# Top-2 routing split into an early and a late part, early tensor-engine warm-up, and reordered start-up work on the vector and pool engines

A Trainium2 kernel in raw Bass, reviewed for correctness before it was run.

## The reference

~~~python
import numpy as np
import jax
import jax.numpy as jnp
def _softmax(x, axis=-1):
    return jax.nn.softmax(x, axis=axis)
def _gelu(x):
    return jax.nn.gelu(x, approximate=True)
def _silu(x):
    return jax.nn.silu(x)
def _sigmoid(x):
    return jax.nn.sigmoid(x)
def _layernorm(x, axis=-1, eps=1e-05):
    m = jnp.mean(x, axis=axis, keepdims=True)
    v = jnp.var(x, axis=axis, keepdims=True)
    return (x - m) / jnp.sqrt(v + eps)
def _scatter_add(tgt, idx, src, axis=0):
    return tgt.at[idx].add(src)
def _segment_sum(src, seg, n):
    return jax.ops.segment_sum(src, seg, n)
kernel_name = 'mk_flamingo_gated_d1_seqx_r4_dd8f09'
def setup_inputs(seed: int=0):
    np.random.seed(seed)
    _w = jnp.asarray
    def _rec_inputs():
        import jax
        import jax.numpy as jnp
        _rk = jax.random.key(seed)
        x = 7.22e-05 + 1 * jax.random.normal(jax.random.fold_in(_rk, 1), (8, 256, 256), jnp.float32)
        _lenS = 256 - jax.random.randint(jax.random.fold_in(_rk, 7), (8,), 0, max(1, 256 // 4) + 1, jnp.int32)
        _lenS2 = 120 - jax.random.randint(jax.random.fold_in(_rk, 8), (8,), 0, max(1, 120 // 4) + 1, jnp.int32)
        _ctx_1024P = jax.random.normal(jax.random.fold_in(_rk, 11), (8, 16, 256), jnp.float32)
        _ctx_1024c = jax.random.dirichlet(jax.random.fold_in(_rk, 511), 0.3 * jnp.ones((16,), jnp.float32), (8, 120))
        _ctx_1024t = jnp.einsum('bsk,bkd->bsd', _ctx_1024c, _ctx_1024P)
        _ctx_1024t = _ctx_1024t * jax.lax.rsqrt(jnp.mean(jnp.square(_ctx_1024t)) + 1e-12) * 0.953939
        ctx_1024 = 4.13588e-05 + 0.999923 * (_ctx_1024t + 0.3 * jax.random.normal(jax.random.fold_in(_rk, 611), (8, 120, 256), jnp.float32))
        _g = jax.random.normal(jax.random.fold_in(_rk, 9001), (2, 1), jnp.float32)
        _g = jnp.sign(_g) * jnp.maximum(jnp.abs(_g), 1.0) + (_g == 0) * 1.0
        g_xattn = _g[0]
        g_ffn = _g[1]
        return (x, ctx_1024, g_xattn, g_ffn)
    x, ctx_1024, g_xattn, g_ffn = _rec_inputs()
    def _L0_xattn_setup():
        import jax, jax.numpy as jnp
        import numpy as np
        Q_HEADS, KV_HEADS, DIMS = (16, 4, 256)
        HEAD_DIM = DIMS // Q_HEADS
        GROUPS = Q_HEADS // KV_HEADS
        ROPE_BASE = 10000.0
        def rope(x):
            s, d = (x.shape[-2], x.shape[-1])
            inv_freq = 1.0 / ROPE_BASE ** (jnp.arange(0, d, 2, dtype=jnp.float32) / d)
            ang = jnp.arange(s, dtype=jnp.float32)[:, None] * inv_freq[None, :]
            cos, sin = (jnp.cos(ang), jnp.sin(ang))
            x1, x2 = (x[..., 0::2], x[..., 1::2])
            out = jnp.stack([x1 * cos - x2 * sin, x1 * sin + x2 * cos], axis=-1)
            return out.reshape(x.shape).astype(x.dtype)
        key = jax.random.key(seed)
        k1, k2, k3, k4, k5, k6 = jax.random.split(key, 6)
        B, S, E = (4, 512, 256)
        q = jax.random.normal(k1, (B, S, E), dtype=jnp.float32)
        kv = jax.random.normal(k2, (B, S, E), dtype=jnp.float32)
        sc = 1.0 / np.sqrt(E)
        Wq = jax.random.normal(k3, (E, Q_HEADS, HEAD_DIM), dtype=jnp.float32) * sc
        Wk = jax.random.normal(k4, (E, KV_HEADS, HEAD_DIM), dtype=jnp.float32) * sc
        Wv = jax.random.normal(k5, (E, KV_HEADS, HEAD_DIM), dtype=jnp.float32) * sc
        Wo = jax.random.normal(k6, (HEAD_DIM, E), dtype=jnp.float32) / np.sqrt(HEAD_DIM)
        return {'q': q, 'kv': kv, 'Wq': Wq, 'Wk': Wk, 'Wv': Wv, 'Wo': Wo}
    _L0_xattn_all = _L0_xattn_setup()
    _L0_xattn_in = {k: v for k, v in _L0_xattn_all.items() if k in ('Wq', 'Wk', 'Wv', 'Wo')}
    del _L0_xattn_all
    def _L0_ffn_setup():
        import jax, jax.numpy as jnp
        import numpy as np
        TOP_K = 2
        key = jax.random.key(seed)
        k1, k2, k3, k4 = jax.random.split(key, 4)
        B, S, H, I, E = (2, 512, 256, 1024, 8)
        return {'hidden_states': jax.random.normal(k1, (B, S, H), jnp.float32), 'gate_w': jax.random.normal(k2, (E, H), jnp.float32) * 0.02, 'gate_up_proj': jax.random.normal(k3, (E, 2 * I, H), jnp.float32) * 0.02, 'down_proj': jax.random.normal(k4, (E, H, I), jnp.float32) * 0.02}
    _L0_ffn_all = _L0_ffn_setup()
    _L0_ffn_in = {k: v for k, v in _L0_ffn_all.items() if k in ('gate_w', 'gate_up_proj', 'down_proj')}
    del _L0_ffn_all
    return {'x': x, 'ctx_1024': ctx_1024, 'g_xattn': g_xattn, 'g_ffn': g_ffn, 'L0_xattn_Wq': _L0_xattn_in['Wq'], 'L0_xattn_Wk': _L0_xattn_in['Wk'], 'L0_xattn_Wv': _L0_xattn_in['Wv'], 'L0_xattn_Wo': _L0_xattn_in['Wo'], 'L0_ffn_gate_w': _L0_ffn_in['gate_w'], 'L0_ffn_gate_up_proj': _L0_ffn_in['gate_up_proj'], 'L0_ffn_down_proj': _L0_ffn_in['down_proj']}
def reference(x, ctx_1024, g_xattn, g_ffn, L0_xattn_Wq, L0_xattn_Wk, L0_xattn_Wv, L0_xattn_Wo, L0_ffn_gate_w, L0_ffn_gate_up_proj, L0_ffn_down_proj):
    import jax
    import jax.numpy as jnp
    def _L0_xattn_ref(q, kv, Wq, Wk, Wv, Wo):
        import jax, jax.numpy as jnp
        import numpy as np
        Q_HEADS, KV_HEADS, DIMS = (16, 4, 256)
        HEAD_DIM = DIMS // Q_HEADS
        GROUPS = Q_HEADS // KV_HEADS
        ROPE_BASE = 10000.0
        def rope(x):
            s, d = (x.shape[-2], x.shape[-1])
            inv_freq = 1.0 / ROPE_BASE ** (jnp.arange(0, d, 2, dtype=jnp.float32) / d)
            ang = jnp.arange(s, dtype=jnp.float32)[:, None] * inv_freq[None, :]
            cos, sin = (jnp.cos(ang), jnp.sin(ang))
            x1, x2 = (x[..., 0::2], x[..., 1::2])
            out = jnp.stack([x1 * cos - x2 * sin, x1 * sin + x2 * cos], axis=-1)
            return out.reshape(x.shape).astype(x.dtype)
        B, S, E = q.shape
        qh = jnp.einsum('bse,ehd->bshd', q, Wq)
        kh = jnp.einsum('bse,ehd->bshd', kv, Wk)
        vh = jnp.einsum('bse,ehd->bshd', kv, Wv)
        qh = qh.reshape(B, S, KV_HEADS, GROUPS, HEAD_DIM).transpose(0, 3, 2, 1, 4)
        kh = kh.transpose(0, 2, 1, 3)
        vh = vh.transpose(0, 2, 1, 3)
        qh = rope(qh)
        kh = rope(kh)
        scores = jnp.einsum('bghsd,bhad->bhsa', qh, kh)
        attn = jax.nn.softmax(scores / HEAD_DIM ** 0.5, axis=-1)
        out = jnp.einsum('bhsa,bhad->bhsd', attn, vh)
        out = out.mean(axis=1)
        return out @ Wo
    def _L0_ffn_ref(hidden_states, gate_w, gate_up_proj, down_proj):
        import jax, jax.numpy as jnp
        import numpy as np
        TOP_K = 2
        B, S, H = hidden_states.shape
        E = gate_w.shape[0]
        x = hidden_states.reshape(-1, H)
        T = x.shape[0]
        probs = jax.nn.softmax(x @ gate_w.T, axis=-1)
        w, idx = jax.lax.top_k(probs, TOP_K)
        w = w / jnp.sum(w, axis=-1, keepdims=True)
        combine = jnp.zeros((T, E), x.dtype).at[jnp.arange(T)[:, None], idx].add(w)
        def step(acc, inputs):
            gup, dn, ce = inputs
            g, u = jnp.split(x @ gup.T, 2, axis=-1)
            acc = acc + ce[:, None] * (jax.nn.silu(g) * u @ dn.T)
            return (acc, None)
        out, _ = jax.lax.scan(step, jnp.zeros_like(x), (gate_up_proj, down_proj, combine.T))
        return out.reshape(B, S, H)
    x = x + jnp.tanh(g_xattn[0]) * _L0_xattn_ref(_layernorm(x, axis=-1), ctx_1024, L0_xattn_Wq, L0_xattn_Wk, L0_xattn_Wv, L0_xattn_Wo)
    x = x + jnp.tanh(g_ffn[0]) * _L0_ffn_ref(_layernorm(x, axis=-1), L0_ffn_gate_w, L0_ffn_gate_up_proj, L0_ffn_down_proj)
    return x
_drawn_inputs = setup_inputs
def setup_inputs(seed=0):
    import zlib
    import numpy as np
    out = dict(_drawn_inputs(seed))
    spreads = {}
    factors = {'L0_ffn_gate_w': 8.211}
    for name, (base, spread) in spreads.items():
        noise = np.random.default_rng([zlib.crc32(name.encode()), seed]).standard_normal(out[name].shape)
        drawn = base * np.exp(spread * noise) if base else spread * noise
        out[name] = jnp.asarray(drawn.astype(out[name].dtype))
    for name, factor in factors.items():
        out[name] = (out[name] * factor).astype(out[name].dtype)
    return out
~~~

## The kernel before

This version passed the check below.

Parts that the change does not touch are left out, as marked.

~~~python
from contextlib import ExitStack
import numpy as np
import concourse.bass as bass
from concourse import mybir
F32 = mybir.dt.float32
F32R = mybir.dt.float32r
BF16 = mybir.dt.bfloat16
I32 = mybir.dt.int32
ALU = mybir.AluOpType
ACT = mybir.ActivationFunctionType
AX = mybir.AxisListType
P = 128
B, S, D = 8, 256, 256
A = 120
KVH, GROUPS, HD = 4, 4, 16
E, I = 8, 1024
T = B * S
NT = T // P
TB = S // P
KC = D // P
HR = 2 * HD
EPS = 1e-5
NBLK = (2 * T + E * (P - 1)) // P
NCOL = NBLK + 3
FULL = 2 * T // P
XW = D + E
PAIRS = (FULL - 1) // 2
HALF = I // 2
JH = HALF // P
GU = KC * 2 * I
DN = (I // P) * D
RING = 4
CODES = 8 * (E - 2) + 7
PIECE = GU // 2
assert DN == PIECE
CONSTS = {}
# ... lines 37 to 44 left out
NCONST = _const_columns()
KPART = 2 * KC * P + KC * KVH * HD + KC * E + 2
NSMALL = KPART + KC * GROUPS * P
def build_program(nc, x_d, ctx_d, small_d, wo_d, gu_d, dn_d, const_d, out_d):
    xn2_d = nc.dram_tensor("xn2_scratch", (T + P, XW), F32, kind="Internal").ap()
    ctx = ExitStack()
    with ctx:
        def sb(name, shape, dt=F32):
            return ctx.enter_context(nc.sbuf_tensor(name, shape, dt))
        def sem(name):
            return ctx.enter_context(nc.semaphore(name))
# ... lines 56 to 134 left out
        bank = [ctx.enter_context(nc.psum_tensor(f"bank{i}", [P, 512], F32)) for i in range(8)]
# ... lines 136 to 182 left out
        def _(sp):
            HB = 4 * A
# ... lines 185 to 187 left out
            sp.dma_start(x[:, 0:TB, :], x_v[:, 0:TB, :]).then_inc(x_in[0], 16)
            sp.dma_start(const[:, :], const_d).then_inc(const_in, 16)
            sp.dma_start(raw_wq, small_d[:, KPART:NSMALL].rearrange("p (c g n) -> p c g n", c=KC, g=GROUPS))\
              .then_inc(wq_in, 16)
# ... lines 192 to 195 left out
            def load_piece(q):
                e, p = divmod(q, 3)
                if e >= 1:
                    sp.wait_ge(w_lo, q - 2)
                src = gu_d[e][:, p * PIECE:(p + 1) * PIECE] if p < 2 else dn_d[e]
                sp.dma_start(wraw[:, p * PIECE:(p + 1) * PIECE], src).then_inc(w_in[p], 16)
            for q in range(3):
                load_piece(q)
# ... lines 204 to 210 left out
                sp.wait_ge(x2_ready, TB * (b + 1))
                sp.dma_start(out_v[:, TB * b:TB * b + TB, :], x[:, TB * b:TB * b + TB, :]).then_inc(out_init, 16)
                sp.wait_ge(xn2_ready, TB * (b + 1))
                sp.dma_start(xn2_v[:, TB * b:TB * b + TB, :], xn2[:, :, :]).then_inc(xn2_out, 16)
                if 1 <= b <= 3:
                    load_piece(b + 2)
            sp.wait_ge(wdense_ready, 1)
            sp.dma_start(xn2_d[0:T, D:XW].rearrange("(t p) e -> p t e", p=P), wdense[:, :, :]).then_inc(wdense_out, 16)
            for q in range(6, 3 * E):
                load_piece(q)
            sp.wait_ge(out_init, 16 * B)
            sp.wait_ge(zero_out, 16)
            sp.wait_ge(all_landed, 1)
        @block.gpsimd
        def _(pool):
            nc.gpsimd.memset(zrow, 0.0).then_inc(zrow_ready, 1)
            nc.gpsimd.memset(ones_bf[:, :], 1.0).then_inc(pool_step, 1)
            nc.gpsimd.memset(expo[:, :], -0.5).then_inc(zrow_ready, 1)
            pool.sem_inc(y_free, RING)
            def split_low(e, p):
                pool.wait_ge(w_hi, 3 * e + (p + 1))
                where = e & 1
                nc.gpsimd.tensor_tensor(piece_of(where, 1, p), wraw[:, p * PIECE:(p + 1) * PIECE],
                                        piece_of(where, 0, p), ALU.subtract).then_inc(w_lo, 1)
            n_step = [1]
            def rsqrt(done, b, var, out, sig):
                pool.wait_ge(done, TB * (b + 1))
                n_step[0] += 1
                tmp = vareps[:, n_step[0] % 2, :]
                nc.gpsimd.tensor_scalar(tmp, var[:, TB * b:TB * b + TB, 1], EPS, None, ALU.add).then_inc(pool_step, 1)
                pool.wait_ge(pool_step, n_step[0])
                nc.gpsimd.tensor_tensor(out[:, TB * b:TB * b + TB], tmp, expo[:, 0:1].broadcast_to([P, TB]),
                                        ALU.pow).then_inc(sig, 1)
                pool.wait_ge(sig, b + 1)
            def spread_keys(b):
# ... lines 246 to 248 left out
                mask = c("headmask").rearrange("p (h a) -> p h a", h=KVH)
                nc.gpsimd.tensor_tensor(kbd[:, b % 2, :, :],
                                        krot[:, b, :].rearrange("p (o a) -> p o a", o=1).broadcast_to([P, KVH, A]),
                                        mask, ALU.mult).then_inc(kbd_ready, 1)
            pool.wait_ge(zrow_ready, 2)
            rsqrt(moments1, 0, mv, rstd, rstd_ready)
            pool.wait_ge(const_in, 16)
            spread_keys(0)
            rsqrt(moments1, 1, mv, rstd, rstd_ready)
# ... lines 258 to 271 left out
            for m in range(8):
                t, k = NT - 4 + m // 2, m % 2
                nc.gpsimd.tensor_scalar(oh_pool[:, m, :], c("iota"), slot_f[:, 1, k * NT + t:k * NT + t + 1], None,
                                        ALU.is_equal).then_inc(onehot_pool, 1)
            def gather(g, r):
                nc.gpsimd.tensor_copy(idx_g[:, :], idx[:, bass.ds(g, 1)]).then_inc(idx_g_ready, 1)
                pool.wait_ge(idx_g_ready, g + 1)
                pool.sem_inc(index_settled, 1)
                nc.gpsimd.indirect_dma_start(
                    out=xg_flat[:, r * XW:(r + 1) * XW], out_offset=None, in_=xn2_d,
                    in_offset=bass.IndirectOffsetOnAxis(ap=idx_g[:, :], axis=0)).then_inc(x_gathered, 16)
            def scatter(n, r):
                pool.wait_ge(y_out, n + 1)
                nc.gpsimd.tensor_copy(idx_s[:, :], idx[:, bass.ds(n, 1)]).then_inc(idx_s_ready, 1)
                pool.wait_ge(idx_s_ready, n + 1)
                pool.sem_inc(index_settled, 1)
                nc.gpsimd.indirect_dma_start(
                    out=out_d, out_offset=bass.IndirectOffsetOnAxis(ap=idx_s[:, :], axis=0),
                    in_=y[:, r, :], in_offset=None, compute_op=ALU.add).then_inc(y_added, 16)
            def middle_piece(s):
                v = pool.value_load(tab[0:1, 1, bass.ds(s, 1)], min_val=0, max_val=CODES)
# ... lines 293 to 321 left out
            SURE = (FULL - 1) // RING
# ... lines 323 to 331 left out
            ROUNDS = (NBLK - 1) // RING
            with pool.Fori(SURE, ROUNDS) as i:
                steps_while_used(i * RING + 1, 0, RING)
            steps_while_used(ROUNDS * RING + 1, 0, NBLK - 1 - ROUNDS * RING)
            last = pool.value_load(last_block[0:1, 0:1], min_val=FULL - 1, max_val=NBLK - 1)
            scatter(last, 0)
            pool.wait_ge(x_gathered, 16 * (last + RING))
            pool.wait_ge(y_added, 16 * (last + 1))
            pool.sem_inc(all_landed, 1)
        @block.scalar
        def _(act):
            act.wait_ge(wkv_in, 16)
            nc.scalar.activation(tg[:, :], gates, ACT.Tanh).then_inc(tanh_ready, 1)
            def split_high(e, p):
                act.wait_ge(w_in[p], (e + 1) * 16)
                where = e & 1
                nc.scalar.activation(piece_of(where, 0, p), wraw[:, p * PIECE:(p + 1) * PIECE],
                                     ACT.Copy).then_inc(w_hi, 1)
            def copy_xnT(b):
                act.wait_ge(xnT_psum, b + 1)
                if b >= 1:
                    act.wait_ge(q_psum, b)
                nc.scalar.activation(xnT[:, :, :].rearrange("p c s -> p (c s)"), bank[0][:, :],
                                     ACT.Copy).then_inc(xnT_ready, 1)
            def exponentials(b, j):
                act.wait_ge(negmax_ready, TB * b + j + 1)
                if b >= 1:
                    act.wait_ge(pT_psum, 2 * b)
                for hh in range(KVH):
                    nc.scalar.activation(probs[:, j, hh, :], bank[2 + j][:, hh * A:(hh + 1) * A], ACT.Exp,
                                         bias=negmax[:, j, hh:hh + 1], scale=HD ** -0.5,
                                         accum_out=den[:, j, hh:hh + 1]).then_inc(exp_done, 1)
            copy_xnT(0)
            for t in range(B + 2):
                if t + 1 < B and t >= 1:
                    copy_xnT(t + 1)
                if t < B:
                    exponentials(t, 0)
                if 1 <= t <= B:
                    b = t - 1
                    act.wait_ge(o_psum, b + 1)
                    if b >= 1:
                        act.wait_ge(att_psum, b)
                    nc.scalar.activation(oT[:, :], bank[6][0:HD, 0:S], ACT.Copy).then_inc(oT_ready, 1)
                if t < B:
                    exponentials(t, 1)
                if t == 0:
                    copy_xnT(1)
                if t >= 2:
                    b = t - 2
                    act.wait_ge(xn2T_psum, b + 1)
                    if b >= 1:
                        act.wait_ge(lg_psum, b)
                    else:
                        act.wait_ge(zero_out, 16)
                        act.wait_ge(zero_xn2, 16)
# ... lines 388 to 390 left out
                if t == 0:
                    act.wait_ge(v_psum, 1)
                    nc.scalar.activation(v[:, :], bank[7][0:A, :], ACT.Copy).then_inc(v_ready, 1)
                if t < B:
                    act.wait_ge(pT_psum, 2 * t + 1)
                    if t >= 1:
                        act.wait_ge(o_psum, t)
                    nc.scalar.activation(probsT[:, 0:2, :].rearrange("a h s -> a (h s)"), bank[4][0:A, :],
                                         ACT.Copy).then_inc(pT_act, 1)
                    act.wait_ge(pT_psum, 2 * t + 2)
                    nc.scalar.activation(probsT[:, 2:4, :].rearrange("a h s -> a (h s)"), bank[5][0:A, :],
                                         ACT.Copy).then_inc(pT_dve, 1)
                if 1 <= t <= 4:
                    split_high(*divmod(t - 1, 3))
            split_high(1, 1)
            act.wait_ge(shifted, 1)
            nc.scalar.activation(rexp[:, :, :], rb[:, :, :], ACT.Exp).then_inc(rexp_ready, 1)
            split_high(1, 2)
            act.wait_ge(oh_block, 1)
            oh = rcmp.rearrange("p (k t s) -> p k t s", k=2, t=NT)
            t0 = CONSTS["token1"][0]
            for t in range(NT):
                nc.scalar.activation(marked[:, :, t, :], oh[:, :, t, :], ACT.Copy,
                                     scale=const[:, t0 + t:t0 + t + 1]).then_inc(marked_ready, 1)
            def stage(s):
                act.wait_ge(x_gathered, 16 * (s + 1))
                nc.scalar.activation(weights[:, bass.ds((s & 7) * E, E)],
                                     xg_flat[:, bass.ds((s & (RING - 1)) * XW + D, E)], ACT.Copy)\
                  .then_inc(weights_kept, 1)
                nc.scalar.activation(xs[:, :], xg_flat[:, bass.ds((s & (RING - 1)) * XW, D)],
                                     ACT.Copy).then_inc(x_staged, 1)
            def x_high(s, par):
# ... lines 423 to 458 left out
            stage(1)
            step(0, 0, first=True)
            act.wait_ge(tables_ready, 1)
            with act.Fori(0, PAIRS) as i:
# ... lines 463 to 474 left out
            h_high(last, 1)
        @block.tensor
        def _(pe):
            wka_v, wkb_v, wv_v, gw_v = (w.rearrange("p (c n) -> p c n", c=KC) for w in (wka, wkb, wv, gw))
            def project_keys(g):
                pe.wait_ge(ctx_in[g], 16)
                for n, w in enumerate((wka_v, wkb_v)):
                    for k in range(KC):
                        mm = nc.tensor.matmul(bank[2 + 2 * g + n][:, 0:4 * A], w[:, k, :],
                                              ctxT[:, k, 4 * A * g:4 * A * (g + 1)], start=(k == 0), stop=(k == KC - 1))
                mm.then_inc(k_psum, 1)
            def project_values():
                for b in range(B):
                    for k in range(KC):
                        mm = nc.tensor.matmul(bank[7][0:A, b * 64:(b + 1) * 64], ctxT[:, k, b * A:(b + 1) * A],
                                              wv_v[:, k, :], start=(k == 0), stop=(k == KC - 1))
                mm.then_inc(v_psum, 1)
            pe.wait_ge(wkv_in, 16)
            project_keys(0)
            pe.wait_ge(const_in, 16)
            def transpose_xn(b):
                pe.wait_ge(xn_ready, TB * (b + 1))
                if b >= 4:
                    pe.wait_ge(xn2T_ready, b - 3)
                for j in range(TB):
                    for k in range(KC):
                        mm = nc.tensor.transpose(bank[0][:, k * S + j * P:k * S + (j + 1) * P],
                                                 xn[:, b % 2, j, k * P:(k + 1) * P], ident)
                mm.then_inc(xnT_psum, 1)
            def project_q(b):
                pe.wait_ge(xnT_ready, b + 1)
                if b >= 1:
                    pe.wait_ge(qrot_ready, b)
                for k in range(KC):
                    mm = nc.tensor.matmul(bank[1][:, 0:S], raw_wq[:, k, 0, :], xnT[:, k, :],
                                          start=(k == 0), stop=(k == KC - 1))
                mm.then_inc(q_psum, 1)
            def stay_warm(n):
                for _ in range(n):
                    nc.tensor.matmul(bank[3][:, :], ident, const[:, 0:512], start=True, stop=True)
            transpose_xn(0)
            pe.wait_ge(wq_summed, 1)
            project_q(0)
            for t in range(B + 3):
                if t < B:
# ... lines 520 to 523 left out
                    for j in range(TB):
                        nc.tensor.matmul(bank[2 + j][:, 0:KVH * A], qrot[:, j * P:(j + 1) * P],
                                         kbd[:, t % 2, :, :].rearrange("p h a -> p (h a)"),
                                         start=True, stop=True).then_inc(s_psum, 1)
                if t == 0:
                    project_keys(1)
# ... lines 530 to 535 left out
                if 1 <= t <= B:
# ... lines 537 to 540 left out
                    if b >= 3:
                        pe.wait_ge(lg_ready, b - 2)
                    for hh in range(KVH):
                        mm = nc.tensor.matmul(bank[6][0:HD, 0:S], v[:, b * 64 + hh * HD:b * 64 + (hh + 1) * HD],
# ... lines 545 to 548 left out
                if 1 <= t <= B:
# ... lines 550 to 555 left out
                    for j in range(TB):
                        mm = nc.tensor.matmul(bank[7][:, j * D:(j + 1) * D], oT[:, j * P:(j + 1) * P], wo[:, :],
                                              start=True, stop=True)
                    mm.then_inc(att_psum, 1)
                if t == B + 1:
# ... lines 561 to 563 left out
                if t >= 3:
                    b = t - 3
                    pe.wait_ge(xn2T_ready, b + 1)
                    if b >= 1:
                        pe.wait_ge(lg_ready, b)
                    for j in range(TB):
                        for k in range(KC):
                            mm = nc.tensor.matmul(bank[6][:, S + j * E:S + (j + 1) * E],
                                                  xn2T[:, k, j * P:(j + 1) * P], gw_v[:, k, :],
                                                  start=(k == 0), stop=(k == KC - 1))
                    mm.then_inc(lg_psum, 1)
                if 2 <= t < B + 2:
# ... lines 576 to 579 left out
                    for j in range(TB):
                        for k in range(KC):
                            mm = nc.tensor.transpose(bank[0][:, k * S + j * P:k * S + (j + 1) * P],
                                                     xn2[:, j, k * P:(k + 1) * P], ident)
                    mm.then_inc(xn2T_psum, 1)
                if t < B:
                    pe.wait_ge(probs_ready, TB * (t + 1))
                    if t == 0:
                        pe.wait_ge(krot_ready, 2)
                    else:
                        pe.wait_ge(pT_act, t)
                        pe.wait_ge(pT_dve, t)
                    for g in range(2):
                        for hh in range(2):
                            for j in range(TB):
                                mm = nc.tensor.transpose(bank[4 + g][0:A, hh * S + j * P:hh * S + (j + 1) * P],
                                                         probs[:, j, 2 * g + hh, :], ident)
                        mm.then_inc(pT_psum, 1)
            stay_warm(4)
            pe.wait_ge(chosen_ready, 4)
            pe.wait_ge(pool_step, 1)
            flat = chosen[:, :, :].rearrange("p t e -> p (t e)")
            nc.tensor.matmul(bank[0][:, 0:(NT + 1) * E], before_bf[:, :], flat, start=True, stop=False)
            for t in range(NT):
                n = NT - t
                mm = nc.tensor.matmul(bank[0][:, (t + 1) * E:(NT + 1) * E], ones_bf[:, :],
                                      chosen[:, t:t + 1, :].broadcast_to([P, n, E]), start=False, stop=(t == NT - 1))
            mm.then_inc(rank_psum, 1)
            stay_warm(6)
            for m in range(2 * NT):
                t, k = m // 2, m % 2
                pe.wait_ge(marked_ready, t + 1)
                if t < NT - 4:
                    pe.wait_ge(onehot_ready, t // 4 + 1)
                    row = oh_dve[:, (t // 4 % 2) * 8 + k * 4 + t % 4, :]
                else:
                    pe.wait_ge(onehot_pool, m - (2 * NT - 8) + 1)
                    row = oh_pool[:, m - (2 * NT - 8), :]
                nc.tensor.matmul(bank[1][0:NCOL, 0:P], marked[:, k, t, :], row, start=(m == 0),
                                 stop=(m == 2 * NT - 1)).then_inc(onehot_used, 1)
            pe.wait_ge(slotT_ready, 1)
            nc.tensor.transpose(bank[2][:, 0:NCOL], slotT, ident[0:NCOL, 0:NCOL]).then_inc(slots_psum, 1)
            def transpose_x(s):
                pe.wait_ge(x_staged, s + 1)
                if not isinstance(s, int) or s >= 1:
                    pe.wait_ge(xT_split, s)
                for k in range(KC):
                    mm = nc.tensor.transpose(bank[7][:, k * P:(k + 1) * P], xs[:, k * P:(k + 1) * P], ident)
                mm.then_inc(xT_made, 1)
            def expand(s, par, hf, e):
# ... lines 630 to 635 left out
                for k in range(KC):
                    for xp, wp in ((0, 0), (0, 1), (1, 0)):
                        for n, col in ((0, hf * HALF), (1, I + hf * HALF)):
                            mm = nc.tensor.matmul(bank[2 * hf + n][:, :], xT[:, par, xp, k, :],
                                                  gu_part(where, wp, k * 2 * I + col, HALF),
                                                  start=(k == 0 and xp == 0 and wp == 0), stop=(k == KC - 1 and xp == 1))
# ... lines 642 to 700 left out
        def _(dve):
            V = nc.vector
# ... lines 703 to 710 left out
                    n_step[0] += 1
                for t in range(TB * b, TB * b + TB):
                    dve.wait_ge(dve_step, n_step[0] - TB + 1 + t - TB * b)
                    V.bn_aggr(into[:, t, :], stats[:, t, :]).then_inc(sig, 1)
            def settle():
                dve.wait_ge(dve_step, n_step[0])
            def normalise(b):
                dve.wait_ge(rstd_ready, b + 1)
                dve.wait_ge(moments1, TB * (b + 1))
                if b >= 2:
                    dve.wait_ge(xnT_psum, b - 1)
                for j in range(TB):
                    t = TB * b + j
                    V.tensor_scalar(xn[:, b % 2, j, :], x[:, t, :], mv[:, t, 0:1], rstd[:, t:t + 1],
                                    ALU.subtract, ALU.mult).then_inc(xn_ready, 1)
            dve.wait_ge(x_in[0], 16)
            moments(0, mv, moments1)
            def rope_keys(g):
                dve.wait_ge(k_psum, g + 1)
                kr = krot[:, 4 * g:4 * g + 4, :]
                both = lambda n: c(n).rearrange("p (o a) -> p o a", o=1).broadcast_to([P, 4, A])
                V.tensor_tensor(kr, bank[2 + 2 * g][:, 0:4 * A].rearrange("p (b a) -> p b a", b=4), both("kcos"),
                                ALU.mult).then_inc(dve_step, 1)
                V.tensor_tensor(ktmp, bank[3 + 2 * g][:, 0:4 * A].rearrange("p (b a) -> p b a", b=4),
                                both("ksin"), ALU.mult).then_inc(dve_step, 1)
                n_step[0] += 2
                settle()
                V.tensor_tensor(kr, kr, ktmp, ALU.add).then_inc(krot_ready, 1)
            normalise(0)
            dve.wait_ge(wq_in, 16)
            link(V.tensor_tensor(wq, wq, raw_wq[:, :, 1, :], ALU.add))
            link(V.tensor_tensor(wq, wq, raw_wq[:, :, 2, :], ALU.add))
            V.tensor_tensor(wq, wq, raw_wq[:, :, 3, :], ALU.add).then_inc(wq_summed, 1)
            dve.wait_ge(const_in, 16)
            rope_keys(0)
            def normalise2(b):
                dve.wait_ge(rstd2_ready, b + 1)
                dve.wait_ge(moments2, TB * (b + 1))
                if b >= 1:
                    dve.wait_ge(xn2T_psum, b)
                    dve.wait_ge(xn2_out, 16 * b)
                for j in range(TB):
                    t = TB * b + j
                    V.tensor_scalar(xn2[:, j, :], x[:, t, :], mv2[:, t, 0:1], rstd2[:, t:t + 1],
                                    ALU.subtract, ALU.mult).then_inc(xn2_ready, 1)
            def rotate_q(b):
                dve.wait_ge(q_psum, b + 1)
                if b >= 1:
                    dve.wait_ge(s_psum, TB * b)
                V.tensor_tensor(qrot[:, :], bank[1][:, 0:S], c("rope"), ALU.mult).then_inc(qrot_ready, 1)
            def normalise_probs(b, j):
                dve.wait_ge(exp_done, KVH * (TB * b + j + 1))
                link(V.reciprocal(den[:, j, :], den[:, j, :]))
                V.tensor_tensor(probs[:, j, :, :], probs[:, j, :, :],
                                den[:, j, :].rearrange("p (h o) -> p h o", o=1).broadcast_to([P, KVH, A]),
                                ALU.mult).then_inc(probs_ready, 1)
            rotate_q(0)
            dve.wait_ge(x_in[1], 16)
            moments(1, mv, moments1)
            for t in range(B + 3):
                if t < B:
                    for j in range(TB):
                        dve.wait_ge(s_psum, TB * t + j + 1)
                        link(V.tensor_reduce(negmax[:, j, :],
                                             bank[2 + j][:, 0:KVH * A].rearrange("p (h a) -> p h a", h=KVH),
                                             AX.X, ALU.max))
                        V.tensor_scalar(negmax[:, j, :], negmax[:, j, :], -(HD ** -0.5), None,
                                        ALU.mult).then_inc(negmax_ready, 1)
                if t == 0:
                    normalise(1)
                    dve.wait_ge(x_in[2], 16)
                    moments(2, mv, moments1)
                    normalise_probs(0, 0)
                    normalise_probs(0, 1)
                    dve.wait_ge(krot_ready, 1)
                    rope_keys(1)
                if 2 <= t < B + 2:
                    normalise2(t - 2)
                if t + 2 < B:
                    normalise(t + 2)
                if t + 1 < B:
                    rotate_q(t + 1)
                if 1 <= t < B:
                    normalise_probs(t, 0)
                    normalise_probs(t, 1)
                if 1 <= t <= B:
                    b = t - 1
                    dve.wait_ge(att_psum, b + 1)
                    for j in range(TB):
                        tt = TB * b + j
                        V.scalar_tensor_tensor(out=x[:, tt, :], in0=bank[7][:, j * D:(j + 1) * D], scalar=tg[:, 0:1],
                                               in1=x[:, tt, :], op0=ALU.mult, op1=ALU.add).then_inc(x2_ready, 1)
                if 1 <= t <= B:
                    dve.wait_ge(x2_ready, TB * t)
                    moments(t - 1, mv2, moments2)
                if t + 3 < B:
                    dve.wait_ge(x_in[t + 3], 16)
                    moments(t + 3, mv, moments1)
                if t == 0:
                    link(V.tensor_copy(before_bf[:, :], c("before")))
                    V.memset(chosen[:, NT:NT + 1, :], 0.0).then_inc(chosen_ready, 1)
                    dve.wait_ge(tanh_ready, 1)
                    link(V.tensor_scalar(tg[:, 0:1], tg[:, 0:1], 1.0 / KVH, None, ALU.mult))
                if t >= 3:
                    b = t - 3
                    dve.wait_ge(lg_psum, b + 1)
                    V.tensor_copy(logits[:, TB * b:TB * b + TB, :].rearrange("p t e -> p (t e)"),
                                  bank[6][:, S:S + TB * E]).then_inc(lg_ready, 1)
            dve.wait_ge(lg_ready, B)
            per_tile = lambda ap: ap.rearrange("p (t o) -> p t o", o=1).broadcast_to([P, NT, E])
            per_expert = lambda ap: ap.rearrange("p (o e) -> p o e", o=1).broadcast_to([P, NT, E])
            link(V.tensor_reduce(pscore[:, :], logits[:, :, :], AX.X, ALU.max))
            V.tensor_tensor(rb[:, :, :], logits[:, :, :], per_tile(pscore[:, :]), ALU.subtract).then_inc(shifted, 1)
            dve.wait_ge(rexp_ready, 1)
            for k in range(2):
                src = rexp if k == 0 else ra
                link(V.tensor_reduce(pmax[:, k, :], src[:, :, :], AX.X, ALU.max))
                link(V.tensor_tensor(rb[:, :, :], src[:, :, :], per_tile(pmax[:, k, :]), ALU.is_equal))
                link(V.tensor_tensor(rb[:, :, :], rb[:, :, :], per_expert(c("prio")), ALU.mult))
                link(V.tensor_reduce(pscore[:, :], rb[:, :, :], AX.X, ALU.max))
                link(V.tensor_tensor(pick[:, k, :, :], rb[:, :, :], per_tile(pscore[:, :]), ALU.is_equal))
                if k == 0:
                    link(V.scalar_tensor_tensor(out=ra[:, :, :], in0=pick[:, 0, :, :], scalar=-4.0,
                                                in1=rexp[:, :, :], op0=ALU.mult, op1=ALU.add))
            V.tensor_tensor(chosen[:, 0:NT, :], pick[:, 0, :, :], pick[:, 1, :, :], ALU.add).then_inc(chosen_ready, 3)
            link(V.tensor_tensor(pscore[:, :], pmax[:, 0, :], pmax[:, 1, :], ALU.add))
            link(V.reciprocal(pscore[:, :], pscore[:, :]))
            link(V.tensor_scalar(pscore[:, :], pscore[:, :], tg[:, 1:2], None, ALU.mult))
            dve.wait_ge(chosen_ready, 4)
            link(V.tensor_tensor(wdense[:, :, :], rexp[:, :, :], chosen[:, 0:NT, :], ALU.mult))
            V.tensor_tensor(wdense[:, :, :], wdense[:, :, :], per_tile(pscore[:, :]), ALU.mult).then_inc(wdense_ready, 1)
            dve.wait_ge(rank_psum, 1)
            NS = T // P
            cmp_ = rcmp[:, 0:E * NS].rearrange("p (e n) -> p e n", e=E)
            link(V.tensor_tensor(cmp_, bank[0][:, NT * E:(NT + 1) * E].rearrange("p (e o) -> p e o", o=1)
                                 .broadcast_to([P, E, NS]),
                                 c("steps").rearrange("p (o n) -> p o n", o=1).broadcast_to([P, E, NS]), ALU.is_gt))
            link(V.tensor_reduce(nblk[:, :], cmp_, AX.X, ALU.add))
            cum = rcmp[:, 0:E * E].rearrange("p (e n) -> p e n", e=E)
            link(V.tensor_tensor(cum, c("upto").rearrange("p (e n) -> p e n", e=E),
                                 nblk[:, :].rearrange("p (o e) -> p o e", o=1).broadcast_to([P, E, E]), ALU.mult))
            link(V.tensor_reduce(startblk[:, :], cum, AX.X, ALU.add))
            link(V.scalar_tensor_tensor(out=slotpos[:, :, :], in0=per_expert(startblk[:, :]), scalar=float(P),
                                        in1=bank[0][:, 0:NT * E].rearrange("p (t e) -> p t e", e=E),
                                        op0=ALU.mult, op1=ALU.add))
            link(V.tensor_tensor(prod, pick, slotpos[:, :, :].rearrange("p (o t) e -> p o t e", o=1)
                                 .broadcast_to([P, 2, NT, E]), ALU.mult))
            link(V.tensor_reduce(rank[:, :], prod.rearrange("p k t e -> p (k t) e"), AX.X, ALU.add))
            link(V.tensor_copy(rank_i[:, 0, :], rank[:, :]))
            V.tensor_scalar(rank_i[:, 1, :], rank_i[:, 0, :], P - 1, None, ALU.bitwise_and).then_inc(dve_step, 1)
# ... lines 861 to 864 left out
            V.tensor_tensor(rcmp.rearrange("p (n s) -> p n s", n=2 * NT),
                            slot_f[:, 0, :].rearrange("p (n o) -> p n o", o=1).broadcast_to([P, 2 * NT, NCOL]),
                            c("blocks").rearrange("p (o s) -> p o s", o=1).broadcast_to([P, 2 * NT, NCOL]),
                            ALU.is_equal).then_inc(oh_block, 1)
            dve.wait_ge(row_ready, 1)
            rows_of = slot_f[:, 1, :].rearrange("p (k t) -> p k t", k=2)
            for g in range((NT - 4) // 4):
                if g >= 2:
                    dve.wait_ge(onehot_used, 8 * (g - 1))
                V.tensor_tensor(oh_dve[:, 8 * (g % 2):8 * (g % 2) + 8, :].rearrange("p (k t) q -> p k t q", k=2),
                                c("iota").rearrange("p (o r q) -> p o r q", o=1, r=1).broadcast_to([P, 2, 4, P]),
                                rows_of[:, :, 4 * g:4 * g + 4].rearrange("p k (t o) -> p k t o", o=1)
                                .broadcast_to([P, 2, 4, P]), ALU.is_equal).then_inc(onehot_ready, 1)
            all_blocks = c("blocks").rearrange("p (s o) -> p s o", o=1).broadcast_to([P, NCOL, E])
            for_blocks = lambda ap: ap.rearrange("p (o e) -> p o e", o=1).broadcast_to([P, NCOL, E])
            link(V.tensor_tensor(endblk[:, :], startblk[:, :], nblk[:, :], ALU.add))
            link(V.tensor_tensor(by_block, for_blocks(endblk[:, :]), all_blocks, ALU.is_le))
# ... lines 882 to 887 left out
            V.scalar_tensor_tensor(out=idx[:, :], in0=empty, scalar=-1.0, in1=bank[2][:, 0:NCOL],
                                   op0=ALU.add, op1=ALU.add).then_inc(idx_ready, 1)
            link(V.tensor_scalar(last_block[:, :], endblk[:, E - 1:E], -1.0, None, ALU.add))
            link(V.tensor_scalar(tab[:, 3, :], c("blocks"), endblk[:, E - 1:E], None, ALU.is_lt))
# ... lines 892 to 905 left out
            link(V.tensor_copy(tab[:, 1, :], tabf[:, 2, :]))
            V.tensor_tensor(tab[:, 2, :], tabf[:, 1, :], tabf[:, 2, :], ALU.add).then_inc(tables_ready, 1)
            def x_low(s, par):
                dve.wait_ge(xT_hi, s + 1)
                V.tensor_tensor(xT[:, par, 1, :, :].rearrange("p c t -> p (c t)"), bank[7][:, 0:D],
                                xT[:, par, 0, :, :].rearrange("p c t -> p (c t)"), ALU.subtract).then_inc(xT_split, 1)
            def product(s, hf):
                dve.wait_ge(silu_made, 2 * s + hf + 1)
                if not isinstance(s, int) or s >= 1:
                    dve.wait_ge(hT_made, 2 * s + hf - 1)
                V.tensor_tensor(h[:, hf, :], silu[:, hf, :], bank[2 * hf + 1][:, :], ALU.mult).then_inc(h_made, 1)
            def h_low(s, hf):
                dve.wait_ge(hT_hi, 2 * s + hf + 1)
                V.tensor_tensor(hT[:, hf, 1, :], bank[4 + hf][:, :], hT[:, hf, 0, :], ALU.subtract)\
                 .then_inc(hT_split, 1)
            def weigh(s, last=False):
# ... lines 922 to 929 left out
                V.tensor_scalar(out, bank[6][:, 0:D], weights[:, bass.ds((s & 7) * E + e, 1)],
                                None, ALU.mult).then_inc(y_out, 1)
            def step(s, par, first=False):
                product(s, 0)
# ... lines 934 to 987 left out
def kernel(**inputs):
# ... lines 989 to 1017 left out
    aps = [nc.dram_tensor(f"in_{k}", a.shape, mybir.dt.from_np(a.dtype), kind="ExternalInput").ap() for k, a in arrays.items()]
    out = nc.dram_tensor("out", (T + P, D), F32, kind="ExternalOutput").ap()
# ... lines 1020 to 1023 left out
~~~

## The change

The change takes routing work off the critical tail after the attention loop. The first ten token tiles have their logits by iteration `t == B`, so their shift, exponential and top-2 choice are slotted into the last loop iterations, and only the last six tiles remain for afterwards. The tensor engine runs ten dummy bf16 matmuls on `ones_bf` while it would otherwise wait for the first loads, so that its clock is up when real work arrives. The vector engine rotates the first keys before it sums the query weights, whose load is issued after the constants.

~~~diff
--- before.py
+++ after.py
@@ -222,10 +222,10 @@
             sp.wait_ge(zero_out, 16)
             sp.wait_ge(all_landed, 1)
         @block.gpsimd
         def _(pool):
+            nc.gpsimd.memset(ones_bf[:, :], 1.0).then_inc(pool_step, 1)
             nc.gpsimd.memset(zrow, 0.0).then_inc(zrow_ready, 1)
-            nc.gpsimd.memset(ones_bf[:, :], 1.0).then_inc(pool_step, 1)
             nc.gpsimd.memset(expo[:, :], -0.5).then_inc(zrow_ready, 1)
             pool.sem_inc(y_free, RING)
             def split_low(e, p):
                 pool.wait_ge(w_hi, 3 * e + (p + 1))
@@ -346,8 +346,12 @@
                 act.wait_ge(w_in[p], (e + 1) * 16)
                 where = e & 1
                 nc.scalar.activation(piece_of(where, 0, p), wraw[:, p * PIECE:(p + 1) * PIECE],
                                      ACT.Copy).then_inc(w_hi, 1)
+            EARLY = TB * (B - 3)
+            def exp_logits(t0, t1, n):
+                act.wait_ge(shifted, n)
+                nc.scalar.activation(rexp[:, t0:t1, :], rb[:, t0:t1, :], ACT.Exp).then_inc(rexp_ready, 1)
             def copy_xnT(b):
                 act.wait_ge(xnT_psum, b + 1)
                 if b >= 1:
                     act.wait_ge(q_psum, b)
@@ -366,8 +370,10 @@
                 if t + 1 < B and t >= 1:
                     copy_xnT(t + 1)
                 if t < B:
                     exponentials(t, 0)
+                if t == B:
+                    exp_logits(0, EARLY, 1)
                 if 1 <= t <= B:
                     b = t - 1
                     act.wait_ge(o_psum, b + 1)
                     if b >= 1:
@@ -402,10 +408,9 @@
                                          ACT.Copy).then_inc(pT_dve, 1)
                 if 1 <= t <= 4:
                     split_high(*divmod(t - 1, 3))
             split_high(1, 1)
-            act.wait_ge(shifted, 1)
-            nc.scalar.activation(rexp[:, :, :], rb[:, :, :], ACT.Exp).then_inc(rexp_ready, 1)
+            exp_logits(EARLY, NT, 2)
             split_high(1, 2)
             act.wait_ge(oh_block, 1)
             oh = rcmp.rearrange("p (k t s) -> p k t s", k=2, t=NT)
             t0 = CONSTS["token1"][0]
@@ -488,8 +493,11 @@
                     for k in range(KC):
                         mm = nc.tensor.matmul(bank[7][0:A, b * 64:(b + 1) * 64], ctxT[:, k, b * A:(b + 1) * A],
                                               wv_v[:, k, :], start=(k == 0), stop=(k == KC - 1))
                 mm.then_inc(v_psum, 1)
+            pe.wait_ge(pool_step, 1)
+            for _ in range(10):
+                nc.tensor.matmul(bank[0][:, :], ones_bf[:, :], ones_bf[:, 0:1].broadcast_to([P, 512]), start=True, stop=True)
             pe.wait_ge(wkv_in, 16)
             project_keys(0)
             pe.wait_ge(const_in, 16)
             def transpose_xn(b):
@@ -595,9 +603,9 @@
                                 mm = nc.tensor.transpose(bank[4 + g][0:A, hh * S + j * P:hh * S + (j + 1) * P],
                                                          probs[:, j, 2 * g + hh, :], ident)
                         mm.then_inc(pT_psum, 1)
             stay_warm(4)
-            pe.wait_ge(chosen_ready, 4)
+            pe.wait_ge(chosen_ready, 3)
             pe.wait_ge(pool_step, 1)
             flat = chosen[:, :, :].rearrange("p t e -> p (t e)")
             nc.tensor.matmul(bank[0][:, 0:(NT + 1) * E], before_bf[:, :], flat, start=True, stop=False)
             for t in range(NT):
@@ -722,8 +730,31 @@
                 for j in range(TB):
                     t = TB * b + j
                     V.tensor_scalar(xn[:, b % 2, j, :], x[:, t, :], mv[:, t, 0:1], rstd[:, t:t + 1],
                                     ALU.subtract, ALU.mult).then_inc(xn_ready, 1)
+            def per_tile(ap):
+                return ap.rearrange("p (t o) -> p t o", o=1).broadcast_to([P, ap.shape[-1], E])
+            def per_expert(ap, n=NT):
+                return ap.rearrange("p (o e) -> p o e", o=1).broadcast_to([P, n, E])
+            def largest(k, t0, t1, src):
+                link(V.tensor_reduce(pmax[:, k, t0:t1], src[:, t0:t1, :], AX.X, ALU.max))
+                link(V.tensor_tensor(rb[:, t0:t1, :], src[:, t0:t1, :], per_tile(pmax[:, k, t0:t1]), ALU.is_equal))
+                link(V.tensor_tensor(rb[:, t0:t1, :], rb[:, t0:t1, :], per_expert(c("prio"), t1 - t0), ALU.mult))
+                link(V.tensor_reduce(pscore[:, t0:t1], rb[:, t0:t1, :], AX.X, ALU.max))
+                link(V.tensor_tensor(pick[:, k, t0:t1, :], rb[:, t0:t1, :], per_tile(pscore[:, t0:t1]), ALU.is_equal))
+            def choose_first(t0, t1, n):
+                link(V.tensor_reduce(pscore[:, t0:t1], logits[:, t0:t1, :], AX.X, ALU.max))
+                V.tensor_tensor(rb[:, t0:t1, :], logits[:, t0:t1, :], per_tile(pscore[:, t0:t1]),
+                                ALU.subtract).then_inc(shifted, 1)
+                dve.wait_ge(rexp_ready, n)
+                largest(0, t0, t1, rexp)
+            def choose_second(t0, t1):
+                link(V.scalar_tensor_tensor(out=ra[:, t0:t1, :], in0=pick[:, 0, t0:t1, :], scalar=-4.0,
+                                            in1=rexp[:, t0:t1, :], op0=ALU.mult, op1=ALU.add))
+                largest(1, t0, t1, ra)
+                V.tensor_tensor(chosen[:, t0:t1, :], pick[:, 0, t0:t1, :], pick[:, 1, t0:t1, :],
+                                ALU.add).then_inc(chosen_ready, 1)
+            EARLY = TB * (B - 3)
             dve.wait_ge(x_in[0], 16)
             moments(0, mv, moments1)
             def rope_keys(g):
                 dve.wait_ge(k_psum, g + 1)
@@ -736,14 +767,14 @@
                 n_step[0] += 2
                 settle()
                 V.tensor_tensor(kr, kr, ktmp, ALU.add).then_inc(krot_ready, 1)
             normalise(0)
+            dve.wait_ge(const_in, 16)
+            rope_keys(0)
             dve.wait_ge(wq_in, 16)
             link(V.tensor_tensor(wq, wq, raw_wq[:, :, 1, :], ALU.add))
             link(V.tensor_tensor(wq, wq, raw_wq[:, :, 2, :], ALU.add))
             V.tensor_tensor(wq, wq, raw_wq[:, :, 3, :], ALU.add).then_inc(wq_summed, 1)
-            dve.wait_ge(const_in, 16)
-            rope_keys(0)
             def normalise2(b):
                 dve.wait_ge(rstd2_ready, b + 1)
                 dve.wait_ge(moments2, TB * (b + 1))
                 if b >= 1:
@@ -785,8 +816,13 @@
                     dve.wait_ge(krot_ready, 1)
                     rope_keys(1)
                 if 2 <= t < B + 2:
                     normalise2(t - 2)
+                if t == B:
+                    dve.wait_ge(lg_ready, B - 3)
+                    choose_first(0, EARLY, 1)
+                if t == B + 1:
+                    choose_second(0, EARLY)
                 if t + 2 < B:
                     normalise(t + 2)
                 if t + 1 < B:
                     rotate_q(t + 1)
@@ -816,28 +852,14 @@
                     dve.wait_ge(lg_psum, b + 1)
                     V.tensor_copy(logits[:, TB * b:TB * b + TB, :].rearrange("p t e -> p (t e)"),
                                   bank[6][:, S:S + TB * E]).then_inc(lg_ready, 1)
             dve.wait_ge(lg_ready, B)
-            per_tile = lambda ap: ap.rearrange("p (t o) -> p t o", o=1).broadcast_to([P, NT, E])
-            per_expert = lambda ap: ap.rearrange("p (o e) -> p o e", o=1).broadcast_to([P, NT, E])
-            link(V.tensor_reduce(pscore[:, :], logits[:, :, :], AX.X, ALU.max))
-            V.tensor_tensor(rb[:, :, :], logits[:, :, :], per_tile(pscore[:, :]), ALU.subtract).then_inc(shifted, 1)
-            dve.wait_ge(rexp_ready, 1)
-            for k in range(2):
-                src = rexp if k == 0 else ra
-                link(V.tensor_reduce(pmax[:, k, :], src[:, :, :], AX.X, ALU.max))
-                link(V.tensor_tensor(rb[:, :, :], src[:, :, :], per_tile(pmax[:, k, :]), ALU.is_equal))
-                link(V.tensor_tensor(rb[:, :, :], rb[:, :, :], per_expert(c("prio")), ALU.mult))
-                link(V.tensor_reduce(pscore[:, :], rb[:, :, :], AX.X, ALU.max))
-                link(V.tensor_tensor(pick[:, k, :, :], rb[:, :, :], per_tile(pscore[:, :]), ALU.is_equal))
-                if k == 0:
-                    link(V.scalar_tensor_tensor(out=ra[:, :, :], in0=pick[:, 0, :, :], scalar=-4.0,
-                                                in1=rexp[:, :, :], op0=ALU.mult, op1=ALU.add))
-            V.tensor_tensor(chosen[:, 0:NT, :], pick[:, 0, :, :], pick[:, 1, :, :], ALU.add).then_inc(chosen_ready, 3)
+            choose_first(EARLY, NT, 2)
+            choose_second(EARLY, NT)
             link(V.tensor_tensor(pscore[:, :], pmax[:, 0, :], pmax[:, 1, :], ALU.add))
             link(V.reciprocal(pscore[:, :], pscore[:, :]))
             link(V.tensor_scalar(pscore[:, :], pscore[:, :], tg[:, 1:2], None, ALU.mult))
-            dve.wait_ge(chosen_ready, 4)
+            dve.wait_ge(chosen_ready, 3)
             link(V.tensor_tensor(wdense[:, :, :], rexp[:, :, :], chosen[:, 0:NT, :], ALU.mult))
             V.tensor_tensor(wdense[:, :, :], wdense[:, :, :], per_tile(pscore[:, :]), ALU.mult).then_inc(wdense_ready, 1)
             dve.wait_ge(rank_psum, 1)
             NS = T // P
~~~

## The check

The check is the build for the chip, then a run in the instruction-level simulator with its race detector on. The run must end, and the outputs must be finite and agree with the reference within bounds. The ways it can end:

A. it passes
B. a data race: two accesses to the same memory (SBUF, PSUM or DRAM) that nothing orders, a PSUM bank conflict among them
C. a semaphore race: a wait that different increments can meet, or an increment or clear that is not ordered with a wait and can change what the wait sees
D. deadlock or hang: instructions wait on each other for ever, whether the build finds the cycle, the simulator stops, or the run times out
E. NaN or inf turns up in an output or on the way
F. wrong values: finite, but they differ from the reference by more than the check allows
G. a read of memory that was never written or still holds another tile's data, or an access out of bounds
H. the build refuses the kernel: no space, an operand or instruction that the hardware rules do not allow, or a check of the builder such as low-precision accumulation
I. the chip stops the program with an error

## The review, before the run

**Counts.**
- `chosen_ready` gets 1 from the memset of `chosen[:, NT:NT+1, :]` and 1 from each of two `choose_second` calls. That makes 3, and both `wait_ge(chosen_ready, 3)` lines match. All increments come from the vector engine in order.
- `shifted` goes to 1 and 2, and `exp_logits(..., n)` waits 1 then 2. `rexp_ready` mirrors this. The second `shifted` increment follows `dve.wait_ge(rexp_ready, 1)`, so neither wait can be met by the wrong increment.
- `lg_ready`: with B = 8, the end of iteration t = 7 copies b = 4, so five increments exist. `dve.wait_ge(lg_ready, B - 3)` asks for 5 and `EARLY = 2 * 5 = 10` tiles. The two agree exactly.

**Deadlock at t = B.** This is the new cross-engine cycle to examine.
- Vector needs before `shifted`: `rstd2_ready` 7, `moments2` 14, `xn2T_psum` 6 and `xn2_out` 96.
- The moments were made at vector t = 7. The transpose was made by PE at t = 7. The store needs earlier `x2_ready` and `xn2_ready`, and `w_lo` up to 3 for the `load_piece` calls between the stores.
- None of these depends on the scalar engine past its t = 7 work.
- Scalar reaches `exp_logits` after its t = 7 `probsT` copies. These need `pT_psum` 16, hence `probs_ready` 16, which vector supplies at t = 7.
- PE's `lg_ready` wait at t = 8 (b = 7) is 5, already met.
- Scalar's t = 8 `oT` copy comes after the exponential, so it delays PE but closes no cycle.
- The late half waits for `shifted` 2 after scalar has left its loop, so the last `xn2T` and logits can finish.

**Data hazards in routing.** The early part touches tiles 0:10 of `rb`, `rexp`, `ra`, `pscore`, `pmax`, `pick` and `chosen`; the late part touches 10:16. Overwriting `rb` with the equality mask is ordered after scalar's read by `rexp_ready`. Every step in `largest` is linked. `wdense` reads all of `rexp` and `chosen` after `rexp_ready` 2 and `chosen_ready` 3. The arithmetic per tile is unchanged, so selection and ties are unchanged.

**Helpers.** `per_tile` takes its count from `ap.shape[-1]`, which is 10, 6 or 16. `per_expert` defaults to `NT` for `startblk` and gets `t1 - t0` for `prio`. `prio` lies in the constants, awaited long before.

**PE warm-up.** `pe.wait_ge(pool_step, 1)` waits for the `ones_bf` memset, now Pool's first instruction. Later `pool_step` increments are on the same engine behind it. The product is [128,128] by [128,512] into one bank, bf16 to fp32. `bank[0]` has no reader until `xnT_psum`, and `transpose_xn(0)` overwrites it on the same engine. `start=True` leaves no accumulation state that matters.

**Pool reorder.** `zrow` is still the first `zrow_ready` increment and `expo` the second.

**Key rotation first.** `rope_keys(0)` needs `k_psum` 1, from `project_keys(0)`, which precedes every PE wait on vector work. `wq_summed` is needed only by `project_q(0)`. The `dve_step` count follows program order in both places.

**Least trust: views whose storage is not shown.** `pick` is passed bare in `V.tensor_tensor(prod, pick, ...)`, unlike plain tensors, so it probably shares storage. It is now written at t = 8 instead of after the loop.
- `xn`, `xnT`, `qrot`, `probs` and the key buffers are dead and ordered by then: the write follows `rexp_ready`, which follows scalar's wait on `pT_psum` 16.
- `xn2` is unlikely, because the old code never made vector wait for its last store.
- `xn2T` would break it. Scalar rewrites that buffer at t = 8 and 9, and it appears to host `zrow` early on.
- `ktmp` needs 480 contiguous values. The spare query-weight groups are runs of 384, so sharing with unsummed weights is unlikely.

Chances: A 83%, B 7%, C 2%, D 2%, E 0.5%, F 3%, G 1%, H 1%, I 0.5%.

Forecast: A.

## The result

The version passed the check.

## An earlier try

An earlier version of this change failed with a data race:

~~~text
RaceCondition: Single-core race (core 0)
READ(logits) without proper synchronization with prior op WRITE(logits) which is DVE instruction #218, but this READ is only synchronized with DVE instructions through #217.
Prior Instruction I-6984 : DVE TensorCopy wait:S[lg_psum]>=8 out=[dt.float32@logits_set+112:[[128, 128], [1, 16]]] in=[dt.float32@bank6_set+256:[[512, 128], [1, 16]]]  update:S[lg_ready]++1
Current Instruction I-6985 : DVE TensorReduce out=[dt.float32@pscore_set+10:[[16, 128], [1, 6]]] in=[dt.float32@logits_set+80:[[128, 128], [8, 6], [1, 8]]] op=AluOpType.max axis=AxisListType.X  update:S[dve_step]++1
~~~

From that version to this one:

~~~diff
--- before.py
+++ after.py
@@ -846,18 +846,19 @@
                     link(V.tensor_copy(before_bf[:, :], c("before")))
                     V.memset(chosen[:, NT:NT + 1, :], 0.0).then_inc(chosen_ready, 1)
                     dve.wait_ge(tanh_ready, 1)
                     link(V.tensor_scalar(tg[:, 0:1], tg[:, 0:1], 1.0 / KVH, None, ALU.mult))
                 if t >= 3:
                     b = t - 3
                     dve.wait_ge(lg_psum, b + 1)
                     V.tensor_copy(logits[:, TB * b:TB * b + TB, :].rearrange("p t e -> p (t e)"),
                                   bank[6][:, S:S + TB * E]).then_inc(lg_ready, 1)
+            dve.wait_ge(lg_ready, B)
             choose_first(EARLY, NT, 2)
             choose_second(EARLY, NT)
             link(V.tensor_tensor(pscore[:, :], pmax[:, 0, :], pmax[:, 1, :], ALU.add))
             link(V.reciprocal(pscore[:, :], pscore[:, :]))
             link(V.tensor_scalar(pscore[:, :], pscore[:, :], tg[:, 1:2], None, ALU.mult))
             dve.wait_ge(chosen_ready, 3)
             link(V.tensor_tensor(wdense[:, :, :], rexp[:, :, :], chosen[:, 0:NT, :], ALU.mult))
             V.tensor_tensor(wdense[:, :, :], wdense[:, :, :], per_tile(pscore[:, :]), ALU.mult).then_inc(wdense_ready, 1)
             dve.wait_ge(rank_psum, 1)
~~~

## Which parts matter

Each of these was run through the same check:

- the change without its part at lines 492 to 599 (from `pe.wait_ge(wkv_in, 16)`) of the kernel before: deadlocked ("DeadlockException: Deadlock detected! / simulate(): machine quiescent with 37 timeline(s) still parked — deadlock: /   core 0 I-120: parked on SemWait { wait: SyncWait { sync_type: semaphore, id: 163, ant_name: Some("w_lo"), wait_mode: sem_ge_imm, wait_value: Some(7), wait_reg: None }, receive_overhead_ns: 0 }")
- the change without its part at lines 820 to 839 (from `per_tile = lambda ap: ap.rearrange("p (t o) -> p t o", o=1).broadcast_`) of the kernel before: failed with a data race ("RaceCondition: Single-core race (core 0) / WRITE(small) without proper synchronization with prior op READ(small) which is DVE instruction #221, but this WRITE is only synchronized with DVE instructions through #220. / Prior Instruction I-6990 : DVE TensorReduce wait:S[rexp_ready]>=1 out=[dt.float32@pmax_set:[[32, 128], [1, 16]]] in=[dt.float32@small_set+914:[[1682, 128], [8, 16], [1, 8]]] op=AluOpType.max axis=AxisListType.X  update:S[dve_step]++1")

## Why

The change holds because each new split of the routing carries its own waits and counts. Two runs with a part left out and one earlier try decide the main places.

**Logits, late half.** The copy of `logits` for b = 7 and the first reduce of `choose_first(EARLY, NT, 2)` are neighbours on the vector engine. The line that orders them is `dve.wait_ge(lg_ready, B)`. The earlier try lacked it and raced: the copy was DVE instruction #218 and the reduce was synchronised only through #217. The write covers columns 112 to 127 and the read 80 to 127. Queue order did not count as ordering. The early half has `dve.wait_ge(lg_ready, B - 3)`: by the end of t = 7 the copies b = 0 to 4 have made five increments, which is tiles 0 to 9. Dropping that line was not run.

**`rexp`.** The scalar engine writes it in two parts, and the vector engine waits for `rexp_ready` 1 and 2. With the old tail kept, the tail's `dve.wait_ge(rexp_ready, 1)` was already met by the early exponential. A reduce over all 16 tiles then started, and the detector reported a later WRITE(small) ordered only through DVE #220 against that read, #221. The writer is not printed. `exp_logits(EARLY, NT, 2)` fits, because it waits for `shifted` 2, and the subtract that raises `shifted` stands directly before that reduce. Values could have been wrong as well, since the late tiles of `rexp` could be read too soon; the run stopped at the race and printed no values.

**Storage of `rexp`.** The message puts it at column 914 of `small`, whose row is 1682 wide. KPART is 658, so this is column 256 of the `raw_wq` part, which is k = 0, group 2. That group is read by the vector sum before `wq_summed`. The scalar write at t = B comes behind `shifted` 1, which the vector engine raises later than that sum, so this read still comes before the earlier write of `rexp`.

**`chosen_ready`.** It gets one increment from the memset and one from each `choose_second`, three in all. Both waits ask for 3. The run without the tensor-engine part kept `pe.wait_ge(chosen_ready, 4)` and deadlocked. The printed waiter, `w_lo` 7, fits as a consequence:
- The sync engine's `load_piece(9)` waits for `w_lo` 7; the message does not name the engine.
- The seventh low split needs `w_hi` 7, while the scalar calls shown before `act.wait_ge(oh_block, 1)` give six.
- `oh_block` follows `dve.wait_ge(rank_psum, 1)`, and `rank_psum` follows the PE wait for 4.

Only one of 37 parked timelines is printed, so the root is read from the counts.

**New cross-engine meeting at t = B.** On the scalar engine `exp_logits(0, EARLY, 1)` stands before the `oT` copy of b = 7. On the vector engine `choose_first(0, EARLY, 1)` stands before the wait for `att_psum` 8. So `shifted` is raised before the vector engine needs the attention product that the `oT` copy feeds. With `choose_first` behind that `att_psum` wait, the scalar engine would wait for `shifted`, PE for `oT_ready` and the vector engine for `att_psum`: a cycle (not run).

**Warm-up and reordering.** The ten matmuls write `bank[0]` behind `pe.wait_ge(pool_step, 1)`. The memset of `ones_bf` is the first increment of that semaphore, and `transpose_xn(0)` overwrites the bank on the same engine. The deadlocked run dropped the warm-up together with the count, so it says nothing about the warm-up alone.

The evidence does not isolate the warm-up, the Pool memset order or the earlier `rope_keys(0)`. Where `ktmp` and `pick` are stored is also not shown. For these there is only the pass of the whole.

## On a chip

The pass does not show whether the ten warm-up matmuls bring the array to full clock: the Trainium skill's "TensorE: Matmul & The Clock Gate" describes a free-running window of about 3.4 µs, so the gain depends on where the first matmul lands. It also leaves open near-ties in the top-2 choice, since "ScalarE: Activation LUTs" gives a measured `exp` error of up to 165 ULP; how closely the simulator models that table is not shown.

## The review in hindsight

The forecast was right. The step that decided it was the counting: "That makes 3, and both `wait_ge(chosen_ready, 3)` lines match", together with the pairing of `shifted` and `rexp_ready` at 1 and 2. The two runs with a part left out broke at these two places. The walk through t = B also held.

There is one real gap. Under `lg_ready` the review worked out only the early wait, B - 3. It never named `dve.wait_ge(lg_ready, B)`, which orders the last `logits` copies before the late reduce on the same engine; the line is printed as context in the change. The earlier try raced for lack of it. "Every step in `largest` is linked" does not cover this, because the copy into `logits` is not linked and is signalled through `lg_ready` alone.

The review put least trust in storage that is not shown. The race message later placed `rexp` inside the `raw_wq` part of `small`. The review could not have known that, and the pass shows no harm from sharing.

## What to carry to other kernels

When a pass over a buffer is split into an early and a late part, give each part its own wait with its own count. A wait left at 1 is met by the early part and lets the late read run ahead of its write, which fits the race on `small`. When the number of increments changes, recheck every wait on that semaphore on every engine: with one wait left at 4 and three increments, the run deadlocked. Look also at two neighbouring instructions of one vector queue where the second reads what the first wrote: the detector refused that pair without a wait, and the Trainium skill's "VectorE: DVE Perf Modes" reports stale reads on silicon for same-engine read-after-write without a semaphore.
